# A change to a kernel

A Trainium2 kernel in raw Bass for eight cores. Each change is traced through the code before it is run; then its result is given, and at the end why.

## The inputs

From the reference program:

~~~python
kernel_name = 'mk_recurrent_d2_jaxref_1024_9b3c95'
~~~

The reference program's inputs, by name, type and shape, before any split over the cores:

~~~text
L0_attn_x: float32 [8, 4096, 1024]
L0_attn_Wk: float32 [1024, 1024]
L0_attn_Wv: float32 [1024, 1024]
L0_attn_Wr: float32 [1024, 1024]
L0_attn_Wo: float32 [1024, 1024]
L0_attn_time_decay: float32 [1024]
L0_attn_time_first: float32 [1024]
L0_ffn_w_gate: int32 [3072, 1024]
L0_ffn_w_up: int32 [3072, 1024]
L0_ffn_w_down: int32 [1024, 3072]
L1_attn_guidance_trajectories: float32 [512, 1024]
L1_ffn_weight: float32 [1024, 1024]
~~~

## The kernel

This version passes the check below. Parts that the changes do not touch are left out, as marked.

~~~python
import contextlib
import numpy as np
import ml_dtypes
import concourse.bass as bass
import concourse.mybir as mybir
from concourse.bass_utils import run_bass_kernel_spmd
F32 = mybir.dt.float32
BF16 = mybir.dt.bfloat16
I32 = mybir.dt.int32
AF = mybir.ActivationFunctionType
ALU = mybir.AluOpType
AX = mybir.AxisListType.X
S, D, HID, G = 4096, 1024, 3072, 512
T = 512
NT = T // 128
NCH = S // T
DB = D // 128
HB = HID // 128
GB = G // 128
NU = 28
NR = 4
XO = 8
KVR_BANKS = (6, 7, 0, 1, 2, 3)
def _r(t, pat, **kw):
    return t.rearrange(pat, **kw)
def window_weights():
    W = 8
    def pw(s, k):
        if s - W + k < 0 or s < 1:
            return 0.0
        w = min(s, W)
        j = k - (W - w)
        return 0.1 + 0.9 * j / (w - 1) if w > 1 else 0.1
    mcat = np.zeros((128, 256), np.float64)
    mfirst = np.zeros((128, 128), np.float64)
    for s in range(128):
        for k in range(W):
            j = s - W + 1 + k
            if j >= 0:
                mcat[j, s] = pw(128 + s, k)
                mfirst[j, s] = pw(s, k)
            else:
                mcat[128 + j, 128 + s] = pw(128 + s, k)
    return mcat.astype(np.float32), mfirst.astype(np.float32)
def build_fused():
    nc = bass.Bass("TRN2", target_bir_lowering=False)
    def dram(name, shape, dt, kind="ExternalInput"):
        return nc.dram_tensor(name, shape, dt, kind=kind).ap()
    x_in = dram("x", [S, D], F32)
    w_kvr = dram("w_kvr", [8, 128, 3072], F32)
    w_gu = dram("w_gu", [12, 128, 4096], I32)
    w_o = dram("w_o", [2, 128, 4096], F32)
    w_d = dram("w_d", [6, 128, 4096], I32)
    td_c = dram("td_c", [128, DB], F32)
    tf_c = dram("tf_c", [128, DB], F32)
    guid_d = dram("guid", [G, D], F32)
    wlT_d = dram("wlT", [D, D], F32)
    ident_d = dram("ident", [128, 128], BF16)
    mcat_d = dram("mcat", [128, 256], F32)
    mfirst_d = dram("mfirst", [128, 128], F32)
    ones_d = dram("ones", [128, 128], F32)
    out_d = dram("out", [S, D], F32, "ExternalOutput")
    b_kvr = dram("b_kvr", [8, 128, 3072], BF16, "Internal")
    b_gu = dram("b_gu", [12, 128, 4096], BF16, "Internal")
    b_o = dram("b_o", [2, 128, 4096], BF16, "Internal")
    b_d = dram("b_d", [6, 128, 4096], BF16, "Internal")
    es = contextlib.ExitStack()
    sbt = lambda name, shape, dt: es.enter_context(nc.sbuf_tensor(name, shape, dt))
    ring = [sbt("ring%d" % i, [128, 4096], BF16) for i in range(NR)]
    xbuf = [sbt("xa", [128, NT, D], F32), sbt("xb", [128, NT, D], F32)]
    xn0T = sbt("xn0T", [128, DB, T], BF16)
    kc = [sbt("kc%d" % i, [128, T], BF16) for i in range(2)]
    kvs = sbt("kvs", [128, 8, T], BF16)
    trs = sbt("trs", [128, DB, T], BF16)
    zs = [sbt("zs%d" % i, [128, T], F32) for i in range(2)]
    wkv = [sbt("wkv%d" % i, [128, T], BF16) for i in range(2)]
    h_sb = sbt("h", [128, HB, T], BF16)
    sgt = [sbt("sgt%d" % i, [128, T], BF16) for i in range(2)]
    g0 = [sbt("g0_%d" % i, [128, T], BF16) for i in range(2)]
    t1 = [sbt("t1_%d" % i, [128, T], BF16) for i in range(2)]
    xnt = [sbt("xnt%d" % i, [128, D], BF16) for i in range(2)]
    xn1T = sbt("xn1T", [128, DB, XO + T], BF16)
    eT = sbt("eT", [128, DB, T], BF16)
    dif = sbt("dif", [128, 5, D], BF16)
    exps = [sbt("exp%d" % i, [128, G], BF16) for i in range(2)]
    gwT = sbt("gwT", [128, GB, 128], BF16)
# ... lines 87 to 119 left out
    rsum = sbt("rsum", [128, 2], F32)
    gn2 = sbt("gn2", [128, GB], F32)
    ginv = sbt("ginv", [128, GB], F32)
    aw = sbt("aw", [128, DB], F32)
    awsum = sbt("awsum", [128, 1], F32)
    scaleB = sbt("scaleB", [128, 1], F32)
    rscB = sbt("rscB", [128, 1], F32)
    stmp = sbt("stmp", [128, 1], F32)
    ps = es.enter_context(nc.psum_tensor("ps", [128, 8, 512], F32))
    pt = [es_bank for es_bank in (ps[:, 4, :].bitcast(BF16), ps[:, 5, :].bitcast(BF16))]
    names = ["ident", "consts", "wl_in", "gu_in", "xin00", "xin01", "xin02", "xin03", "xin10", "xin11", "xin12", "xin13",
             "cl0", "cl1", "cl2", "cl3", "ld0", "ld1", "ld2", "ld3", "wb0", "wb1", "wb2", "wb3", "st0", "st1",
             "x0_tp", "x1_tp", "e_tp", "k_mm", "v_mm", "r_mm", "gate_mm", "up_mm", "o_mm", "du_mm", "dn_mm",
             "den_mm", "dots_mm", "gw_mm", "num_mm", "f1_mm", "g_tp", "tot_mm",
             "apre", "k_ev", "th_ev", "x0_ev", "x1_ev", "m2_a", "w_a", "sg_a", "exp_a", "g1_a", "s_ev", "g0_a",
             "gsq_a", "abs_a", "gt_ev",
             "dpre", "bs0_d", "bn0_d", "ap0_d", "t1_d", "x1_d", "bs1_d", "bn1_d", "ap1_d", "col_d", "kv_d",
             "e_d", "dif_ev", "den_d", "mc_d", "rs_d", "mg_d", "gw_ev", "tg_d", "h_d", "scan_d", "wkv_d", "out_d",
             "gnrm_d", "asum_d", "scl_d", "wp_d", "wl_d",
             "ppre", "pstep", "r0_p", "r1_p", "mag_p", "st_p", "x2_p", "ginv_p"]
    q = {n: es.enter_context(nc.semaphore(n)) for n in names}
    xin = [[q["xin%d%d" % (b, j)] for j in range(NT)] for b in range(2)]
    cl = [q["cl%d" % i] for i in range(NR)]
    ld = [q["ld%d" % i] for i in range(NR)]
    wb = [q["wb%d" % i] for i in range(NR)]
    st = [q["st0"], q["st1"]]
    def unit_bf(u):
        if u < 8:
            return b_kvr[u], 3072
        if u < 20:
            return b_gu[u - 8], 4096
        if u in (20, 24):
            return b_o[(u - 20) // 4], 4096
        return b_d[u - 21 if u < 24 else u - 22], 4096
    def unit_in(u):
        if u < 8:
            return w_kvr[u]
        if u < 20:
            return w_gu[u - 8]
        if u in (20, 24):
            return w_o[(u - 20) // 4]
        return w_d[u - 21 if u < 24 else u - 22]
    BF_FROM = (2, 3, 3, 4)
    def wait_landed(e, c, u):
        s = u % NR
        if c < BF_FROM[s]:
            e.wait_ge(cl[s], 16 * (7 * c + u // NR + 1))
        else:
            e.wait_ge(ld[s], 16 * (7 * (c - BF_FROM[s]) + u // NR + 1))
    def wait_written_back(e, c, u):
        s = u % NR
        if c == BF_FROM[s] - 1 and u >= NR:
            e.wait_ge(wb[s], 16 * (u // NR))
        elif c == BF_FROM[s] and u < NR:
            e.wait_ge(wb[s], 16 * 7)
    def wait_consumed(e, n):
        c, u = n // NU, n % NU
        if u < 8:
            e.wait_ge(q["r_mm"], 8 * c + u + 1)
        elif u < 20:
            e.wait_ge(q["up_mm"], 24 * c + 2 * (u - 8) + 2)
        elif u == 20 or u == 24:
            e.wait_ge(q["o_mm"], 8 * c + u - 16)
        elif u == 23 or u == 27:
            e.wait_ge(q["dn_mm"], 8 * c + u - 19)
        else:
            e.wait_ge(q["du_mm"], 4 * c + (u - 20 if u < 24 else u - 22))
    def xtile(c, j):
        return xbuf[c % 2][:, j, :]
    xn1_flat = _r(xn1T[:], "p b t -> p (b t)").bitcast(F32)
    eT_flat = _r(eT[:], "p b t -> p (b t)").bitcast(F32)
    dif_flat = _r(dif[:], "p a d -> p (a d)").bitcast(F32)
    guid_st = [tg[0][:], tg[1][:], xn1_flat[:, 0:D], xn1_flat[:, D:2 * D]]
    wl_st = [xbuf[1][:, j, :] for j in range(NT)] + [eT_flat[:, 0:D], eT_flat[:, D:2 * D],
                                                     dif_flat[:, 0:D], dif_flat[:, D:2 * D]]
    def sp(e):
        def load_x(c, j):
            r0 = c * T + j * 128
            e.dma_start(out=xtile(c, j), in_=x_in[r0:r0 + 128, :]).then_inc(xin[c % 2][j], 16)
        def store(t):
            e.wait_ge(q["x2_p"], t + 1)
            e.dma_start(out=out_d[t * 128:(t + 1) * 128, :], in_=tg[t % 2][:]).then_inc(st[t % 2], 16)
        def write_back(c, u):
            if 0 <= c and c == BF_FROM[u % NR] - 1:
                dst, cols = unit_bf(u)
                wait_landed(e, c, u)
                e.dma_start(out=dst, in_=ring[u % NR][:, 0:cols]).then_inc(wb[u % NR], 16)
# ... lines 207 to 236 left out
    def pool(e):
        steps = [0]
        def fence(ins):
            ins.then_inc(q["pstep"], 1)
            steps[0] += 1
            e.wait_ge(q["pstep"], steps[0])
        def rsqrt(dst, v, n, done):
            y, a = py_[:, 0:n], pa_[:, 0:n]
            fence(e.tensor_tensor(y, v, mhalf[:, 0:n], ALU.pow))
            fence(e.tensor_tensor(a, y, y, ALU.mult))
            fence(e.tensor_tensor(a, a, v, ALU.mult))
            fence(e.tensor_scalar(a, a, -0.5, 1.5, ALU.mult, ALU.add))
            ins = e.tensor_tensor(dst, y, a, ALU.mult)
            if done is None:
                fence(ins)
            else:
                ins.then_inc(q[done], 1)
        def cast(c, u):
            s = u % NR
            if c >= min(NCH, BF_FROM[s]):
                return
            _, cols = unit_bf(u)
            wait_consumed(e, c * NU + u - NR)
            wait_written_back(e, c, u)
            e.dma_start(out=ring[s][:, 0:cols], in_=unit_in(u)).then_inc(cl[s], 16)
        def first_cast(u):
            e.dma_start(out=ring[u][:, 0:3072], in_=unit_in(u)).then_inc(cl[u], 16)
        def ln0_rstd(c, j):
            e.wait_ge(q["bn0_d"], 4 * c + j + 1)
            fence(e.tensor_scalar(pv_[:, 0:1], mv0[:, j, 1:2], 1e-5, None, ALU.add))
            rsqrt(rstd0[:, j:j + 1], pv_[:, 0:1], 1, "r0_p")
        def ln1_rstd(c, j):
            e.wait_ge(q["bn1_d"], 4 * c + j + 1)
            fence(e.tensor_scalar(pv_[:, 0:1], mv1[:, j, 1:2], 1e-5, None, ALU.add))
            rsqrt(rstd1[:, j:j + 1], pv_[:, 0:1], 1, "r1_p")
        def window_stats(c):
            if c > 0:
                e.wait_ge(q["den_mm"], c)
                e.wait_ge(q["mg_d"], 4 * c)
                e.tensor_copy(w5[:, 0:1], w5[:, NT:NT + 1])
            e.wait_ge(q["m2_a"], 4 * (c + 1))
# ... lines 278 to 287 left out
        def last_add(c, i):
            t = 4 * c + i
            e.wait_ge(q["tg_d"], t + 1)
            e.tensor_tensor(tg[t % 2][:], tg[t % 2][:], xtile(c, i), ALU.add).then_inc(q["x2_p"], 1)
        def guidance_norms():
            e.wait_ge(q["gsq_a"], 4)
            fence(e.tensor_scalar(pv_[:], gn2[:], 1e-16, None, ALU.max))
            rsqrt(ginv[:], pv_[:], GB, "ginv_p")
# ... lines 296 to 299 left out
        for j in range(NT):
            ln0_rstd(0, j)
            if j > 0:
                first_cast(j)
        for c in range(NCH):
            for u in range(NU):
                if c > 0:
# ... lines 307 to 309 left out
                    elif u == 5:
                        window_stats(c - 1)
                    elif u >= 10 and u < 20 and u % 3 == 1:
                        last_add(c - 1, (u - 10) // 3)
                elif u == 10:
                    guidance_norms()
                if u == 20 and c + 1 < NCH:
                    for j in range(NT):
                        ln0_rstd(c + 1, j)
                cast(c + (u + NR) // NU, (u + NR) % NU)
        for j in range(NT):
            ln1_rstd(NCH - 1, j)
        window_stats(NCH - 1)
        for i in range(NT):
            last_add(NCH - 1, i)
    def pe(e):
        def flip(bank, src, done):
            for b in range(DB):
                m = e.transpose(pt[bank][:, b * 128:(b + 1) * 128], src(b), identb[:])
            m.then_inc(q[done], 1)
        def x0_flip(c, j):
            e.wait_ge(q["ap0_d"], 4 * c + j + 1)
            if j >= 2:
                e.wait_ge(q["x0_ev"], 4 * c + j - 1)
            elif c == 1:
                e.wait_ge(q["scl_d"], 3)
                e.wait_ge(q["gt_ev"], 4)
            elif c > 1:
                e.wait_ge(q["gw_ev"], 4 * (c - 2) + j + 3)
            flip(j % 2, lambda b: xnt[j % 2][:, b * 128:(b + 1) * 128], "x0_tp")
        def x1_flip(c, j):
            e.wait_ge(q["ap1_d"], 4 * c + j + 1)
            if j >= 2:
                e.wait_ge(q["x1_ev"], 4 * c + j - 1)
            elif c + 1 < NCH:
                e.wait_ge(q["x0_ev"], 4 * (c + 1) + j + 3)
            else:
                e.wait_ge(q["gw_ev"], 4 * (c - 1) + j + 3)
            flip(j % 2, lambda b: xnt[j % 2][:, b * 128:(b + 1) * 128], "x1_tp")
        def e_flip(c, j):
            e.wait_ge(q["e_d"], 4 * c + j + 1)
            if j >= 2:
                e.wait_ge(q["dif_ev"], 4 * c + j - 1)
            else:
                e.wait_ge(q["x1_ev"], 4 * c + j + 3)
            flip(j % 2, lambda b: eT[:, b, j * 128:(j + 1) * 128], "e_tp")
        def den(c):
            e.wait_ge(q["w_a"], c + 1)
            e.wait_ge(q["dif_ev"], 4 * c + 4)
            o = ps[:, 5, 0:NT]
            if c == 0:
                e.matmul(o[:, 0:1], mfirst[:], w5[:, 1:2], start=True, stop=True)
                e.matmul(o[:, 1:NT], mcat[:, 0:128], w5[:, 2:NT + 1], start=True, stop=False)
                m = e.matmul(o[:, 1:NT], mcat[:, 128:256], w5[:, 1:NT], start=False, stop=True)
            else:
                e.matmul(o, mcat[:, 0:128], w5[:, 1:NT + 1], start=True, stop=False)
                m = e.matmul(o, mcat[:, 128:256], w5[:, 0:NT], start=False, stop=True)
            m.then_inc(q["den_mm"], 1)
        def dots(c, i):
            if i == 0:
                e.wait_ge(q["dif_ev"], 4 * c + 4)
            elif i == 1:
                e.wait_ge(q["den_d"], 2 * c + 1)
            else:
                e.wait_ge(q["gw_ev"], 4 * c + i - 1)
            for b in range(DB):
                m = e.matmul(ps[:, 4 + i % 2, :], eT[:, b, i * 128:(i + 1) * 128], guid_nT[:, b, :],
                             start=(b == 0), stop=(b == DB - 1))
            m.then_inc(q["dots_mm"], 1)
        def f1(c, i, bank):
            t = 4 * c + i
            if bank == 6:
                if i > 0:
                    e.wait_ge(q["tg_d"], t)
                else:
                    e.wait_ge(q["k_ev"], 8 * (c + 1) + 7)
                    e.wait_ge(q["kv_d"], 8 * (c + 1) + 7)
            elif i >= 2:
                e.wait_ge(q["g1_a"], t - 1)
            if c == 0 and i == 0:
                e.wait_ge(q["wl_d"], 8)
            e.wait_ge(q["x1_ev"], t + 1)
            for b in range(DB):
                for h2 in range(2):
                    m = e.matmul(ps[:, bank + h2, :], xn1T[:, b, XO + i * 128:XO + (i + 1) * 128],
                                 wl_tern[:, b, h2 * 512:(h2 + 1) * 512], start=(b == 0), stop=(b == DB - 1))
            m.then_inc(q["f1_mm"], 1)
        def gws(c, i):
            t = 4 * c + i
            e.wait_ge(q["mg_d"], t + 1)
            for gi in range(GB):
                o = ps[:, 4 + i % 2, gi * 128:(gi + 1) * 128]
                m = e.matmul(o, exps[t % 2][:, gi * 128:(gi + 1) * 128], mg[t % 2][:, 0:128],
                             start=True, stop=(t == 0))
                if t > 0:
                    m = e.matmul(o, exps[1 - t % 2][:, gi * 128:(gi + 1) * 128],
                                 mg[1 - t % 2][:, 128:256], start=False, stop=True)
            m.then_inc(q["gw_mm"], 1)
        def num(c, i, own):
            t = 4 * c + i
            if own:
                if i > 0:
                    e.wait_ge(q["tg_d"], t)
                else:
                    e.wait_ge(q["s_ev"], 8 * (c + 1))
            else:
                e.wait_ge(q["g1_a"], t + 1)
            e.wait_ge(q["mc_d"], t + 1)
            for h2 in range(2):
                e.matmul(ps[:, 6 + h2, :], mc[t % 2][:, 0:128], dif[:, t % 5, h2 * 512:(h2 + 1) * 512],
                         start=True, stop=False)
            if t > 0:
                for h2 in range(2):
                    e.matmul(ps[0:32, 6 + h2, :], mc[1 - t % 2][:, 128:160],
                             dif[:, (t - 1) % 5, h2 * 512:(h2 + 1) * 512], start=False, stop=False)
            e.wait_ge(q["gw_ev"], t + 1)
            for gi in range(GB):
                for h2 in range(2):
                    m = e.matmul(ps[:, 6 + h2, :], gwT[:, gi, :], guidb[:, gi, h2 * 512:(h2 + 1) * 512],
                                 start=False, stop=(gi == GB - 1))
            m.then_inc(q["num_mm"], 1)
        def kvr(c):
            if c == NCH:
                for j in range(NT):
                    x1_flip(c - 1, j)
                f1(c - 1, 0, 0)
                for j in range(NT):
                    e_flip(c - 1, j)
                f1(c - 1, 1, 2)
                return
            e.wait_ge(q["x0_ev"], 4 * c + 4)
            for eb in range(DB):
                wait_landed(e, c, eb)
                wv = ring[eb % NR][:, 0:3072].rearrange("p (k i e) -> p k i e", k=3, i=DB)
                for k, done, evicted in ((0, "k_mm", "k_ev"), (1, "v_mm", "kv_d"), (2, "r_mm", "th_ev")):
                    n = 3 * eb + k
                    if n >= 6:
                        e.wait_ge(q[evicted], 8 * c + eb - 1)
                    elif c > 0 and n < 2:
                        e.wait_ge(q["s_ev"], 8 * c - 1 + n)
                    elif c > 0:
                        e.wait_ge(q["g0_a"], 8 * (c - 1) + 4 + n - 1)
                    for i in range(DB):
                        m = e.matmul(ps[:, KVR_BANKS[n % 6], :], wv[:, k, i, :], xn0T[:, i, :],
                                     start=(i == 0), stop=(i == DB - 1))
                    m.then_inc(q[done], 1)
                if c > 0:
                    if eb < 2:
                        x1_flip(c - 1, 2 * eb)
                        x1_flip(c - 1, 2 * eb + 1)
                    elif eb < 4:
                        e_flip(c - 1, 2 * eb - 4)
                        e_flip(c - 1, 2 * eb - 3)
        def ug(c):
            if c == NCH:
                L = c - 1
                den(L)
                dots(L, 0)
                dots(L, 1)
                gws(L, 0)
                num(L, 0, True)
                f1(L, 2, 0)
                dots(L, 2)
                gws(L, 1)
                num(L, 1, True)
# ... lines 475 to 481 left out
            for hb in range(HB):
# ... lines 483 to 485 left out
                wv = ring[u % NR][:].rearrange("p (b k i e) -> p b k i e", b=2, k=2, i=DB)
                for k, done, evicted in ((0, "gate_mm", "sg_a"), (1, "up_mm", "h_d")):
                    if hb >= 2:
                        e.wait_ge(q[evicted], 24 * c + hb - 1)
                    elif hb == 0 and k == 0:
                        e.wait_ge(q["th_ev"], 8 * c + 7)
                    elif hb == 0:
                        e.wait_ge(q["k_ev"], 8 * c + 8)
                    elif k == 0:
                        e.wait_ge(q["kv_d"], 8 * c + 8)
                    else:
                        e.wait_ge(q["th_ev"], 8 * c + 8)
                    for i in range(DB):
# ... lines 499 to 527 left out
        def od(c):
            for h2 in range(2):
                u = 20 + 4 * h2
                wait_landed(e, c, u)
                if h2 == 0:
                    e.wait_ge(q["out_d"], 8 * c + 8)
                wv = ring[u % NR][:].rearrange("p (i e) -> p i e", i=DB)
                for j in range(NT):
# ... lines 536 to 538 left out
                    elif c > 0:
                        e.wait_ge(q["tg_d"], 4 * c)
                    else:
                        e.wait_ge(q["kv_d"], 7)
                        e.wait_ge(q["k_ev"], 7)
                    for i in range(DB):
                        m = e.matmul(ps[:, 6 + j % 2, :], trs[:, i, j * 128:(j + 1) * 128], wv[:, i, :],
                                     start=(i == 0), stop=(i == DB - 1))
                    m.then_inc(q["o_mm"], 1)
                if h2 == 0:
                    e.wait_ge(q["h_d"], 24 * c + 24)
                elif c + 1 < NCH:
                    x0_flip(c + 1, 3)
                for v in range(3):
# ... lines 553 to 555 left out
                    for j in range(NT):
                        if v == 0 and h2 == 1:
                            e.wait_ge(q["g0_a"], 8 * c + j + 1)
                        for b in range(8):
                            m = e.matmul(ps[:, j, :], h_sb[:, 8 * v + b, j * 128:(j + 1) * 128], wv[:, b, :],
                                         start=(v == 0 and b == 0), stop=(v == 2 and b == 7))
                        if v == 2:
                            m.then_inc(q["dn_mm"], 1)
                        elif j == NT - 1:
                            m.then_inc(q["du_mm"], 1)
                    if h2 == 0 and c + 1 < NCH:
                        x0_flip(c + 1, v)
        e.wait_ge(q["ident"], 16)
        for j in range(NT):
            x0_flip(0, j)
        for c in range(NCH + 1):
            kvr(c)
            ug(c)
            if c < NCH:
                od(c)
    def dve(e):
        def ln0_stats(c, j):
            e.wait_ge(xin[c % 2][j], 16 * (c // 2 + 1))
            e.bn_stats(bst0[:, j, 0:6], xtile(c, j)[:, 0:512])
            e.bn_stats(bst0[:, j, 6:12], xtile(c, j)[:, 512:1024]).then_inc(q["bs0_d"], 1)
            e.wait_ge(q["bs0_d"], 4 * c + j + 1)
            e.bn_aggr(mv0[:, j, :], bst0[:, j, :]).then_inc(q["bn0_d"], 1)
        def ln0_apply(c, j):
            if j >= 2:
                e.wait_ge(q["x0_tp"], 4 * c + j - 1)
            elif c == 1:
                e.wait_ge(q["g_tp"], 4)
            elif c > 1:
                e.wait_ge(q["x1_tp"], 4 * (c - 2) + j + 3)
            e.wait_ge(q["r0_p"], 4 * c + j + 1)
            e.tensor_scalar(xnt[j % 2][:], xtile(c, j), mv0[:, j, 0:1], rstd0[:, j:j + 1],
                            ALU.subtract, ALU.mult).then_inc(q["ap0_d"], 1)
        def residual(c, h2, j):
            n = 8 * c + 4 * h2 + j
            half = slice(h2 * 512, (h2 + 1) * 512)
            e.wait_ge(q["g0_a"], n + 1)
            e.wait_ge(q["s_ev"], n + 1)
            e.tensor_tensor(t1[j % 2][:], kvs[:, 4 * h2 + j, :], g0[j % 2][:], ALU.mult).then_inc(q["t1_d"], 1)
            e.wait_ge(q["t1_d"], n + 1)
            e.tensor_tensor(xtile(c, j)[:, half], xtile(c, j)[:, half], t1[j % 2][:], ALU.add
                            ).then_inc(q["x1_d"], 1)
            e.wait_ge(q["x1_d"], n + 1)
            e.bn_stats(bst1[:, j, 6 * h2:6 * h2 + 6], xtile(c, j)[:, half]).then_inc(q["bs1_d"], 1)
            if h2 == 1:
                e.wait_ge(q["bs1_d"], n + 1)
                e.bn_aggr(mv1[:, j, :], bst1[:, j, :]).then_inc(q["bn1_d"], 1)
        def ln1_apply(c, j):
            if j >= 2:
                e.wait_ge(q["x1_tp"], 4 * c + j - 1)
            elif c + 1 < NCH:
                e.wait_ge(q["x0_tp"], 4 * (c + 1) + j + 3)
            e.wait_ge(q["r1_p"], 4 * c + j + 1)
            e.tensor_scalar(xnt[j % 2][:], xtile(c, j), mv1[:, j, 0:1], rstd1[:, j:j + 1],
                            ALU.subtract, ALU.mult).then_inc(q["ap1_d"], 1)
        def diffs(c, j):
            e.wait_ge(q["x1_ev"], 4 * c + j + 1)
            a = XO + j * 128
            e.tensor_tensor(eT[:, :, j * 128:(j + 1) * 128], xn1T[:, :, a:a + 128], xn1T[:, :, a - 1:a + 127],
                            ALU.subtract).then_inc(q["e_d"], 1)
        def dif_evict(c, j):
            t = 4 * c + j
            e.wait_ge(q["e_tp"], t + 1)
            e.tensor_copy(dif[:, t % 5, :], pt[j % 2]).then_inc(q["dif_ev"], 1)
        def kv(c, eb):
            e.wait_ge(q["k_ev"], 8 * c + eb + 1)
            e.wait_ge(q["v_mm"], 8 * c + eb + 1)
            e.tensor_tensor(kvs[:, eb, :], ps[:, KVR_BANKS[(3 * eb + 1) % 6], :], kc[eb % 2][:], ALU.mult
                            ).then_inc(q["kv_d"], 1)
        def recur(c, eb):
            n = 8 * c + eb
            z = zs[eb % 2]
            e.wait_ge(q["kv_d"], n + 1)
            e.tensor_tensor_scan(z[:], dec[:, eb:eb + 1].broadcast_to([128, T]), kvs[:, eb, :],
                                 zcarry[:, eb:eb + 1], ALU.mult, ALU.add).then_inc(q["scan_d"], 1)
            e.wait_ge(q["scan_d"], n + 1)
            e.scalar_tensor_tensor(wkv[eb % 2][:, 0:1], kvs[:, eb, 0:1], eu[:, eb:eb + 1], zcarry[:, eb:eb + 1],
                                   ALU.mult, ALU.add)
            e.scalar_tensor_tensor(wkv[eb % 2][:, 1:T], kvs[:, eb, 1:T], eu[:, eb:eb + 1], z[:, 0:T - 1],
                                   ALU.mult, ALU.add).then_inc(q["wkv_d"], 1)
            e.wait_ge(q["wkv_d"], n + 1)
            e.tensor_copy(zcarry[:, eb:eb + 1], z[:, T - 1:T])
            e.wait_ge(q["th_ev"], n + 1)
            e.scalar_tensor_tensor(trs[:, eb, :], trs[:, eb, :], 1.0, wkv[eb % 2][:], ALU.add, ALU.mult
                                   ).then_inc(q["out_d"], 1)
        def window_matrix(c, i):
            t = 4 * c + i
            e.wait_ge(q["st_p"], c + 1)
            if t >= 2:
                e.wait_ge(q["num_mm"], t)
            if t == 0:
                e.tensor_scalar(mc[0][:, 128:160], mcat[:, 128:160], c1s[:, 0:1], None, ALU.mult)
                e.tensor_scalar(mc[0][:, 0:128], mfirst[:], c1s[:, 0:1], None, ALU.mult).then_inc(q["mc_d"], 1)
            else:
                e.tensor_scalar(mc[t % 2][:], mcat[:, 0:160], c1s[:, i:i + 1], None, ALU.mult).then_inc(q["mc_d"], 1)
        def softmax_matrix(c, i):
            t = 4 * c + i
            e.wait_ge(q["exp_a"], t + 1)
            e.reciprocal(rsum[:, t % 2:t % 2 + 1], sume[:, t % 2:t % 2 + 1]).then_inc(q["rs_d"], 1)
            e.wait_ge(q["rs_d"], t + 1)
            if t >= 2:
                e.wait_ge(q["gw_mm"], t)
            r, c2 = rsum[:, t % 2:t % 2 + 1], c2s[:, i:i + 1]
            if t == 0:
                e.tensor_scalar(mg[0][:, 128:256], mcat[:, 128:256], r, c2, ALU.mult, ALU.mult)
                e.tensor_scalar(mg[0][:, 0:128], mfirst[:], r, c2, ALU.mult, ALU.mult).then_inc(q["mg_d"], 1)
            else:
                e.tensor_scalar(mg[t % 2][:], mcat[:], r, c2, ALU.mult, ALU.mult).then_inc(q["mg_d"], 1)
        def gw_evict(c, i):
            t = 4 * c + i
            e.wait_ge(q["gw_mm"], t + 1)
            if t > 0:
                e.wait_ge(q["num_mm"], t)
            e.tensor_copy(gwT[:], ps[:, 4 + i % 2, :].rearrange("p (g t) -> p g t", g=GB)).then_inc(q["gw_ev"], 1)
        def window_sum(c):
            e.wait_ge(q["den_mm"], c + 1)
            e.tensor_scalar_max(rden[:], ps[:, 5, 0:NT], 1e-8).then_inc(q["den_d"], 1)
            e.wait_ge(q["den_d"], 2 * c + 1)
            e.reciprocal(rden[:], rden[:]).then_inc(q["den_d"], 1)
        def trajectory(c, i):
            t = 4 * c + i
            e.wait_ge(q["num_mm"], t + 1)
            e.wait_ge(q["g1_a"], t + 1)
            e.wait_ge(q["den_d"], 2 * c + 2)
            if t >= 2:
                e.wait_ge(st[t % 2], 16 * (t // 2))
            e.scalar_tensor_tensor(tg[t % 2][:], _r(ps[:, 6:8, :], "p a b -> p (a b)"), rden[:, i:i + 1], g1[:],
                                   ALU.mult, ALU.mult).then_inc(q["tg_d"], 1)
        def kvr(c):
            if c > 0:
                L = c - 1
                if L > 0:
                    e.tensor_copy(xn1T[:, :, XO - 1:XO], xn1T[:, :, XO + T - 1:XO + T]).then_inc(q["col_d"], 1)
                for j in range(3):
                    residual(L, 1, j)
                ln1_apply(L, 0)
                residual(L, 1, 3)
                ln1_apply(L, 1)
            if c == NCH:
                ln1_apply(L, 2)
                ln1_apply(L, 3)
                for j in range(NT):
                    diffs(L, j)
                for j in range(NT):
                    dif_evict(L, j)
                return
            if c == 0:
                for eb in range(DB):
                    kv(c, eb)
                return
            kv(c, 0)
            ln1_apply(L, 2)
            ln1_apply(L, 3)
            diffs(L, 0)
            diffs(L, 1)
            kv(c, 1)
            diffs(L, 2)
            diffs(L, 3)
            kv(c, 2)
            dif_evict(L, 0)
            dif_evict(L, 1)
            kv(c, 3)
            dif_evict(L, 2)
            dif_evict(L, 3)
            for eb in range(4, DB):
                kv(c, eb)
        def ug(c):
            L = c - 1
            if c == NCH:
                window_matrix(L, 0)
                window_sum(L)
                for i in range(NT):
                    softmax_matrix(L, i)
                    gw_evict(L, i)
                    if i + 1 < NT:
                        window_matrix(L, i + 1)
                    trajectory(L, i)
                return
            for hb in range(HB):
                n = 24 * c + hb
                e.wait_ge(q["sg_a"], n + 1)
                e.wait_ge(q["up_mm"], n + 1)
                e.tensor_tensor(h_sb[:, hb, :], ps[:, (2 * hb + 1) % 4, :], sgt[hb % 2][:], ALU.mult
                                ).then_inc(q["h_d"], 1)
                if hb % 2 == 0 and hb < 16:
                    recur(c, hb // 2)
                if c > 0:
                    i, at = hb // 6, hb % 6
                    if hb == 0:
                        window_sum(L)
                    if at == 0:
                        window_matrix(L, i)
                    elif at == 1:
                        softmax_matrix(L, i)
                    elif at == 3:
                        gw_evict(L, i)
                    elif at == 4:
                        trajectory(L, i)
                else:
                    prep(hb)
        def prep(hb):
            if 6 <= hb < 10:
# ... lines 762 to 768 left out
                else:
                    e.wait_ge(q["x0_tp"], gi + 3)
                e.tensor_scalar(xnt[gi % 2][:], guid_st[gi], ginv[:, gi:gi + 1], None, ALU.mult
                                ).then_inc(q["gnrm_d"], 1)
# ... lines 773 to 785 left out
            elif hb >= 16:
# ... lines 787 to 790 left out
                e.tensor_scalar(wl_tern[:, i, :], wl_st[i], rscB[:, 0:1], 0.5, ALU.mult, ALU.is_gt)
                e.tensor_scalar(xnt[i % 2][:], wl_st[i], rscB[:, 0:1], -0.5, ALU.mult, ALU.is_lt).then_inc(q["wp_d"], 1)
                e.wait_ge(q["wp_d"], i + 1)
                e.tensor_tensor(wl_tern[:, i, :], wl_tern[:, i, :], xnt[i % 2][:], ALU.subtract).then_inc(q["wl_d"], 1)
        def od(c):
            if c + 1 < NCH:
                ln0_stats(c + 1, 0)
                ln0_stats(c + 1, 1)
# ... lines 799 to 804 left out
            residual(c, 0, 1)
            if c + 1 < NCH:
                ln0_apply(c + 1, 3)
            residual(c, 0, 2)
# ... lines 809 to 813 left out
        for j in range(NT):
            ln0_apply(0, j)
        for c in range(NCH + 1):
            kvr(c)
            if c == 0:
                e.wait_ge(q["apre"], 2)
                e.wait_ge(q["consts"], 80)
            ug(c)
            if c < NCH:
                od(c)
    def act(e):
        def x0_evict(c, j):
            e.wait_ge(q["x0_tp"], 4 * c + j + 1)
            e.copy(xn0T[:, :, j * 128:(j + 1) * 128], _r(pt[j % 2], "p (i t) -> p i t", i=DB)
                   ).then_inc(q["x0_ev"], 1)
        def x1_evict(c, j):
            e.wait_ge(q["x1_tp"], 4 * c + j + 1)
            if j == 3 and c > 0:
                e.wait_ge(q["col_d"], c)
            a = XO + j * 128
            e.copy(xn1T[:, :, a:a + 128], _r(pt[j % 2], "p (i t) -> p i t", i=DB)).then_inc(q["x1_ev"], 1)
        def square(c, j):
            t = 4 * c + j
            e.wait_ge(q["dif_ev"], t + 1)
            if j == 0 and c > 0:
                e.wait_ge(q["st_p"], c)
                e.wait_ge(q["tg_d"], 4 * c)
            if t > 0:
                e.wait_ge(q["m2_a"], t)
            e.activation(g1[:], dif[:, t % 5, :], AF.Square, accum_out=m2[:, j:j + 1]).then_inc(q["m2_a"], 1)
        def weights(c):
            e.wait_ge(q["mag_p"], c + 1)
            e.activation(w5[:, 1:NT + 1], mag[:], AF.Tanh, scale=2.0).then_inc(q["w_a"], 1)
        def softmax_exp(c, i):
            t = 4 * c + i
            e.wait_ge(q["dots_mm"], t + 1)
            e.wait_ge(q["st_p"], c + 1)
            if t >= 2:
                e.wait_ge(q["gw_mm"], t)
                e.wait_ge(q["rs_d"], t - 1)
            e.activation(exps[t % 2][:], ps[:, 4 + i % 2, :], AF.Exp, scale=esc[:, i:i + 1],
                         accum_out=sume[:, t % 2:t % 2 + 1]).then_inc(q["exp_a"], 1)
        def gate1(c, i, bank):
            t = 4 * c + i
            e.wait_ge(q["f1_mm"], t + 1)
            if i > 0:
                e.wait_ge(q["tg_d"], t)
            else:
                e.wait_ge(q["m2_a"], 4 * c + 4)
            e.activation(g1[:], _r(ps[:, bank:bank + 2, :], "p a b -> p (a b)"), AF.Silu, scale=scaleB[:, 0:1]
                         ).then_inc(q["g1_a"], 1)
        def down_gate(c, h2, j):
            n = 8 * c + 4 * h2 + j
            e.wait_ge(q["dn_mm"], n + 1)
            if n >= 2:
                e.wait_ge(q["t1_d"], n - 1)
            e.activation(g0[j % 2][:], ps[:, j, :], AF.Silu, scale=1.0 / 16129.0).then_inc(q["g0_a"], 1)
        def attn_evict(c, h2, j):
            n = 8 * c + 4 * h2 + j
            e.wait_ge(q["o_mm"], n + 1)
            e.activation(kvs[:, 4 * h2 + j, :], ps[:, 6 + j % 2, :], AF.Copy, scale=0.5).then_inc(q["s_ev"], 1)
        def kvr(c):
            L = c - 1
            if c == NCH:
                for j in range(NT):
                    x1_evict(L, j)
                for j in range(NT):
                    square(L, j)
                weights(L)
                return
            for eb in range(DB):
                n = 8 * c + eb
                e.wait_ge(q["k_mm"], n + 1)
                if n >= 2:
                    e.wait_ge(q["kv_d"], n - 1)
                e.copy(kc[eb % 2][:], ps[:, KVR_BANKS[3 * eb % 6], :]).then_inc(q["k_ev"], 1)
                e.wait_ge(q["r_mm"], n + 1)
                if eb == 0 and c > 0:
                    e.wait_ge(q["o_mm"], 8 * c)
                e.activation(trs[:, eb, :], ps[:, KVR_BANKS[(3 * eb + 2) % 6], :], AF.Tanh, scale=0.5
                             ).then_inc(q["th_ev"], 1)
                if c > 0:
                    if eb < 2:
                        x1_evict(L, 2 * eb)
                        x1_evict(L, 2 * eb + 1)
                    elif 3 <= eb < 5:
                        square(L, 2 * eb - 6)
                        square(L, 2 * eb - 5)
                    elif eb == 6:
                        weights(L)
        def ug(c):
            L = c - 1
            if c == NCH:
                gate1(L, 0, 0)
                softmax_exp(L, 0)
                softmax_exp(L, 1)
                gate1(L, 1, 2)
                softmax_exp(L, 2)
                gate1(L, 2, 0)
                softmax_exp(L, 3)
                gate1(L, 3, 2)
                return
            for hb in range(HB):
                n = 24 * c + hb
                if c > 0:
                    if hb % 6 == 1:
                        softmax_exp(L, hb // 6)
                    elif hb % 6 == 2:
                        gate1(L, hb // 6, 6)
                else:
                    prep(hb)
                e.wait_ge(q["gate_mm"], n + 1)
                if n >= 2:
                    e.wait_ge(q["h_d"], n - 1)
                e.activation(sgt[hb % 2][:], ps[:, 2 * hb % 4, :], AF.Silu, scale=1.0 / 127.0
                             ).then_inc(q["sg_a"], 1)
        def prep(hb):
            if 2 <= hb < 6:
                k = hb - 2
                if k == 0:
                    e.wait_ge(q["gu_in"], 16 * GB)
                else:
                    e.wait_ge(q["gsq_a"], k)
                e.activation(g1[:], guid_st[k], AF.Square, accum_out=gn2[:, k:k + 1]).then_inc(q["gsq_a"], 1)
            elif 6 <= hb < 14:
                k = hb - 6
                if k == 0:
                    e.wait_ge(q["wl_in"], 16 * DB)
                    e.wait_ge(q["gsq_a"], 4)
                else:
                    e.wait_ge(q["abs_a"], k)
                e.activation(g1[:], wl_st[k], AF.Abs, accum_out=aw[:, k:k + 1]).then_inc(q["abs_a"], 1)
# ... lines 946 to 990 left out
    def blocks(w, dt):
        w = np.asarray(w, dt)
        o, i = w.shape
        return w.reshape(o // 128, 128, i // 128, 128).transpose(0, 3, 2, 1)
    def halves(w, dt):
        w = np.asarray(w, dt)
        o, i = w.shape
        return w.reshape(2, o // 2, i // 128, 128).transpose(0, 3, 2, 1)
# ... lines 999 to 1015 left out
_NC_CACHE = {}
def kernel(**inputs):
    x = np.asarray(inputs["L0_attn_x"], np.float32)
    B = x.shape[0]
# ... lines 1020 to 1031 left out
~~~

## The check

Each version is built for the chip and then run in the instruction-level simulator with its race detector on. The run must end, and the outputs must be finite and agree with the reference within bounds. A version can fail by a data race, a semaphore race, a deadlock, NaN or inf, wrong values, a read of memory that it has not written, or a refusal by the build. The simulator fills memory that was never written with NaN and refuses most reads of bytes that still belong to an earlier tile.

## Change 1, to the kernel above

~~~diff
--- before.py
+++ after.py
@@ -64,6 +64,7 @@
     b_gu = dram("b_gu", [12, 128, 4096], BF16, "Internal")
     b_o = dram("b_o", [2, 128, 4096], BF16, "Internal")
     b_d = dram("b_d", [6, 128, 4096], BF16, "Internal")
+    row_d = dram("row", [1, D], BF16, "Internal")
     es = contextlib.ExitStack()
     sbt = lambda name, shape, dt: es.enter_context(nc.sbuf_tensor(name, shape, dt))
     ring = [sbt("ring%d" % i, [128, 4096], BF16) for i in range(NR)]
@@ -129,12 +130,12 @@
     pt = [es_bank for es_bank in (ps[:, 4, :].bitcast(BF16), ps[:, 5, :].bitcast(BF16))]
     names = ["ident", "consts", "wl_in", "gu_in", "xin00", "xin01", "xin02", "xin03", "xin10", "xin11", "xin12", "xin13",
              "cl0", "cl1", "cl2", "cl3", "ld0", "ld1", "ld2", "ld3", "wb0", "wb1", "wb2", "wb3", "st0", "st1",
-             "x0_tp", "x1_tp", "e_tp", "k_mm", "v_mm", "r_mm", "gate_mm", "up_mm", "o_mm", "du_mm", "dn_mm",
+             "x0_tp", "x1_tp", "sh0", "sh1", "cr0", "cr1", "row", "k_mm", "v_mm", "r_mm", "gate_mm", "up_mm", "o_mm", "du_mm", "dn_mm",
              "den_mm", "dots_mm", "gw_mm", "num_mm", "f1_mm", "g_tp", "tot_mm",
              "apre", "k_ev", "th_ev", "x0_ev", "x1_ev", "m2_a", "w_a", "sg_a", "exp_a", "g1_a", "s_ev", "g0_a",
              "gsq_a", "abs_a", "gt_ev",
              "dpre", "bs0_d", "bn0_d", "ap0_d", "t1_d", "x1_d", "bs1_d", "bn1_d", "ap1_d", "col_d", "kv_d",
-             "e_d", "dif_ev", "den_d", "mc_d", "rs_d", "mg_d", "gw_ev", "tg_d", "h_d", "scan_d", "wkv_d", "out_d",
+             "row0_d", "e_d", "dif_d", "den_d", "mc_d", "rs_d", "mg_d", "gw_ev", "tg_d", "h_d", "scan_d", "wkv_d", "out_d",
              "gnrm_d", "asum_d", "scl_d", "wp_d", "wl_d",
              "ppre", "pstep", "r0_p", "r1_p", "mag_p", "st_p", "x2_p", "ginv_p"]
     q = {n: es.enter_context(nc.semaphore(n)) for n in names}
@@ -143,6 +144,8 @@
     ld = [q["ld%d" % i] for i in range(NR)]
     wb = [q["wb%d" % i] for i in range(NR)]
     st = [q["st0"], q["st1"]]
+    sh = [q["sh0"], q["sh1"]]
+    cr = [q["cr0"], q["cr1"]]
     def unit_bf(u):
         if u < 8:
             return b_kvr[u], 3072
@@ -346,16 +349,9 @@
             else:
                 e.wait_ge(q["gw_ev"], 4 * (c - 1) + j + 3)
             flip(j % 2, lambda b: xnt[j % 2][:, b * 128:(b + 1) * 128], "x1_tp")
-        def e_flip(c, j):
-            e.wait_ge(q["e_d"], 4 * c + j + 1)
-            if j >= 2:
-                e.wait_ge(q["dif_ev"], 4 * c + j - 1)
-            else:
-                e.wait_ge(q["x1_ev"], 4 * c + j + 3)
-            flip(j % 2, lambda b: eT[:, b, j * 128:(j + 1) * 128], "e_tp")
         def den(c):
             e.wait_ge(q["w_a"], c + 1)
-            e.wait_ge(q["dif_ev"], 4 * c + 4)
+            e.wait_ge(q["x1_ev"], 4 * c + 4)
             o = ps[:, 5, 0:NT]
             if c == 0:
                 e.matmul(o[:, 0:1], mfirst[:], w5[:, 1:2], start=True, stop=True)
@@ -367,7 +363,8 @@
             m.then_inc(q["den_mm"], 1)
         def dots(c, i):
             if i == 0:
-                e.wait_ge(q["dif_ev"], 4 * c + 4)
+                e.wait_ge(q["x1_ev"], 4 * c + 4)
+                e.wait_ge(q["e_d"], 4 * c + 4)
             elif i == 1:
                 e.wait_ge(q["den_d"], 2 * c + 1)
             else:
@@ -433,8 +430,6 @@
                 for j in range(NT):
                     x1_flip(c - 1, j)
                 f1(c - 1, 0, 0)
-                for j in range(NT):
-                    e_flip(c - 1, j)
                 f1(c - 1, 1, 2)
                 return
             e.wait_ge(q["x0_ev"], 4 * c + 4)
@@ -454,12 +449,11 @@
                                      start=(i == 0), stop=(i == DB - 1))
                     m.then_inc(q[done], 1)
                 if c > 0:
-                    if eb < 2:
-                        x1_flip(c - 1, 2 * eb)
-                        x1_flip(c - 1, 2 * eb + 1)
-                    elif eb < 4:
-                        e_flip(c - 1, 2 * eb - 4)
-                        e_flip(c - 1, 2 * eb - 3)
+                    if eb == 0:
+                        x1_flip(c - 1, 0)
+                        x1_flip(c - 1, 1)
+                    elif eb < 3:
+                        x1_flip(c - 1, eb + 1)
         def ug(c):
             if c == NCH:
                 L = c - 1
@@ -587,6 +581,7 @@
                 e.wait_ge(q["g_tp"], 4)
             elif c > 1:
                 e.wait_ge(q["x1_tp"], 4 * (c - 2) + j + 3)
+                e.wait_ge(cr[j], 16 * 2 * (c - 1))
             e.wait_ge(q["r0_p"], 4 * c + j + 1)
             e.tensor_scalar(xnt[j % 2][:], xtile(c, j), mv0[:, j, 0:1], rstd0[:, j:j + 1],
                             ALU.subtract, ALU.mult).then_inc(q["ap0_d"], 1)
@@ -607,6 +602,8 @@
         def ln1_apply(c, j):
             if j >= 2:
                 e.wait_ge(q["x1_tp"], 4 * c + j - 1)
+                e.wait_ge(q["dif_d"], 4 * c + j - 1)
+                e.wait_ge(cr[j % 2], 16 * (2 * c + 1))
             elif c + 1 < NCH:
                 e.wait_ge(q["x0_tp"], 4 * (c + 1) + j + 3)
             e.wait_ge(q["r1_p"], 4 * c + j + 1)
@@ -617,10 +614,16 @@
             a = XO + j * 128
             e.tensor_tensor(eT[:, :, j * 128:(j + 1) * 128], xn1T[:, :, a:a + 128], xn1T[:, :, a - 1:a + 127],
                             ALU.subtract).then_inc(q["e_d"], 1)
-        def dif_evict(c, j):
+        def token_diffs(c, j):
             t = 4 * c + j
-            e.wait_ge(q["e_tp"], t + 1)
-            e.tensor_copy(dif[:, t % 5, :], pt[j % 2]).then_inc(q["dif_ev"], 1)
+            e.wait_ge(sh[j % 2], 32 * (2 * c + j // 2 + 1))
+            if j > 0:
+                e.wait_ge(cr[(j - 1) % 2], 16 * (2 * c + (j - 1) // 2 + 1))
+            elif c > 0:
+                e.wait_ge(q["row"], 16 * c)
+            else:
+                e.wait_ge(q["row0_d"], 1)
+            e.tensor_tensor(dif[:, t % 5, :], xnt[j % 2][:], dif[:, t % 5, :], ALU.subtract).then_inc(q["dif_d"], 1)
         def kv(c, eb):
             e.wait_ge(q["k_ev"], 8 * c + eb + 1)
             e.wait_ge(q["v_mm"], 8 * c + eb + 1)
@@ -690,37 +693,41 @@
                 L = c - 1
                 if L > 0:
                     e.tensor_copy(xn1T[:, :, XO - 1:XO], xn1T[:, :, XO + T - 1:XO + T]).then_inc(q["col_d"], 1)
+                else:
+                    e.memset(dif[0:1, 0, :], 0.0).then_inc(q["row0_d"], 1)
                 for j in range(3):
                     residual(L, 1, j)
                 ln1_apply(L, 0)
                 residual(L, 1, 3)
                 ln1_apply(L, 1)
             if c == NCH:
+                token_diffs(L, 0)
                 ln1_apply(L, 2)
+                token_diffs(L, 1)
                 ln1_apply(L, 3)
+                token_diffs(L, 2)
+                token_diffs(L, 3)
                 for j in range(NT):
                     diffs(L, j)
-                for j in range(NT):
-                    dif_evict(L, j)
                 return
             if c == 0:
                 for eb in range(DB):
                     kv(c, eb)
                 return
             kv(c, 0)
+            token_diffs(L, 0)
             ln1_apply(L, 2)
+            token_diffs(L, 1)
             ln1_apply(L, 3)
+            kv(c, 1)
             diffs(L, 0)
             diffs(L, 1)
-            kv(c, 1)
+            kv(c, 2)
+            token_diffs(L, 2)
+            token_diffs(L, 3)
             diffs(L, 2)
+            kv(c, 3)
             diffs(L, 3)
-            kv(c, 2)
-            dif_evict(L, 0)
-            dif_evict(L, 1)
-            kv(c, 3)
-            dif_evict(L, 2)
-            dif_evict(L, 3)
             for eb in range(4, DB):
                 kv(c, eb)
         def ug(c):
@@ -832,9 +839,27 @@
                 e.wait_ge(q["col_d"], c)
             a = XO + j * 128
             e.copy(xn1T[:, :, a:a + 128], _r(pt[j % 2], "p (i t) -> p i t", i=DB)).then_inc(q["x1_ev"], 1)
+        def shift(c, j):
+            t = 4 * c + j
+            if t >= 5:
+                e.wait_ge(q["num_mm"], t - 3)
+            if j == 0 and c > 0:
+                e.wait_ge(cr[1], 16 * 2 * c)
+                e.dma_start(out=dif[0:1, t % 5, :], in_=row_d).then_inc(q["row"], 16)
+            e.wait_ge(q["ap1_d"], t + 1)
+            e.dma_start(out=dif[1:113, t % 5, :], in_=xnt[j % 2][0:112, :]).then_inc(sh[j % 2], 16)
+            e.dma_start(out=dif[113:128, t % 5, :], in_=xnt[j % 2][112:127, :]).then_inc(sh[j % 2], 16)
+            if j < 3:
+                if t >= 4:
+                    e.wait_ge(q["num_mm"], t - 2)
+                e.dma_start(out=dif[0:1, (t + 1) % 5, :], in_=xnt[j % 2][127:128, :]).then_inc(cr[j % 2], 16)
+            elif c + 1 < NCH:
+                if c > 0:
+                    e.wait_ge(q["row"], 16 * c)
+                e.dma_start(out=row_d, in_=xnt[j % 2][127:128, :]).then_inc(cr[j % 2], 16)
         def square(c, j):
             t = 4 * c + j
-            e.wait_ge(q["dif_ev"], t + 1)
+            e.wait_ge(q["dif_d"], t + 1)
             if j == 0 and c > 0:
                 e.wait_ge(q["st_p"], c)
                 e.wait_ge(q["tg_d"], 4 * c)
@@ -876,6 +901,7 @@
             L = c - 1
             if c == NCH:
                 for j in range(NT):
+                    shift(L, j)
                     x1_evict(L, j)
                 for j in range(NT):
                     square(L, j)
@@ -893,9 +919,14 @@
                 e.activation(trs[:, eb, :], ps[:, KVR_BANKS[(3 * eb + 2) % 6], :], AF.Tanh, scale=0.5
                              ).then_inc(q["th_ev"], 1)
                 if c > 0:
-                    if eb < 2:
-                        x1_evict(L, 2 * eb)
-                        x1_evict(L, 2 * eb + 1)
+                    if eb == 0:
+                        shift(L, 0)
+                        shift(L, 1)
+                        x1_evict(L, 0)
+                        x1_evict(L, 1)
+                    elif eb < 3:
+                        shift(L, eb + 1)
+                        x1_evict(L, eb + 1)
                     elif 3 <= eb < 5:
                         square(L, 2 * eb - 6)
                         square(L, 2 * eb - 5)
~~~

### Trace

1. The diff, hunk by hunk.
   - A DRAM tensor `row_d` [1, D] BF16 is added.
   - Semaphores `e_tp` and `dif_ev` go; `sh0`, `sh1`, `cr0`, `cr1`, `row`, `row0_d`, `dif_d` come.
   - PE: `e_flip` is removed; `den` and `dots` wait on `x1_ev` (`dots` also on `e_d`); x1 flips move to eb 0, 1, 2.
   - DVE: `ln0_apply` and `ln1_apply` gain waits on `cr`/`dif_d`; `dif_evict` becomes `token_diffs`; `kvr` is reordered; a memset of `dif[0:1, 0, :]` is added.
   - ACT: `shift` issues DMAs from `xnt` to `dif` and through `row_d`; `square` waits on `dif_d`.

2. Operands. `dif[1:113]` takes 112 rows, `dif[113:128]` takes 15 from `xnt[112:127]`; together they place row p-1 at row p. All DMAs are BF16 to BF16 between SBUF and DRAM from ACT, so no cast is involved. `token_diffs` has inputs and output starting at partition 0. The values match the old path: the old one transposed differences of the same BF16 values, and chunk 0 still subtracts zero at row 0. SBUF does not grow.

3. Who fills row 0 of `dif`? For t=0 the memset, awaited by `row0_d` ≥ 1. For j=1..3 the carry from tile j-1: j=1 waits `cr0` ≥ 16*(2c+1), j=2 waits `cr1` ≥ 16*(2c+1), j=3 waits `cr0` ≥ 16*(2c+2). For j=0, c>0 the `row` DMA, one per chunk, awaited at 16*c. Each count equals all increments issued up to that point, so every byte is written before its read.

4. Can `sh` be met by mixed increments? Tile j posts 2*16. `sh0` after tile (c,2) is 32*(2c+2), the awaited value. Tile (c,2) is shifted only after `ap1_d` 4c+3, whose `ln1_apply` waited `dif_d` ≥ 4c+1, so tile 0's full 32 had arrived. The Trainium skill warns about two in-flight DMAs on one semaphore, but here only their full sum is used. Likewise `cr0` for (c,2) follows a wait for (c,0), and `cr1` for (c+1,1) follows ACT's `e.wait_ge(cr[1], 16 * 2 * c)` in `shift(c+1,0)`. Closed.

5. Slot reuse in `dif`, five slots. The shift into t%5 meets readers num(t-5) and num(t-4); `num_mm` ≥ t-3 covers both. The carry into (t+1)%5 meets num(t-4) and num(t-3); `num_mm` ≥ t-2 covers them. At t=5: shift needs 2, carry needs 3, and four nums ran in `ug(1)`. At t=30: carry needs 28, exactly those finished by `ug(7)`. Earlier `square` reads precede num through `m2_a`, `st_p` and `mc_d`. The staging use of `dif` as `wl_st[6]`, `wl_st[7]` ended in DVE prep, before `ap1_d` 1.

6. Deadlock? Middle chunk: PE runs eb 0 and flips 0, 1. ACT copies k(0), shifts 0, 1 and evicts 0, 1. DVE does kv(0), `token_diffs` 0, `ln1_apply` 2 (`x1_tp`, `dif_d`, `cr0` all available), `token_diffs` 1, `ln1_apply` 3. PE eb 1 then flips 2; eb 2 needs `kv_d` 8c+1, given by kv(0). ACT eb 2 shifts 3, after which kv(2) and `token_diffs` 3 have what they need. In kvr(8) ACT alternates shift and evict while DVE interleaves `token_diffs` with `ln1_apply`; no cycle appears.

7. PSUM banks 4 and 5. `den` writes bank 5 after `x1_ev` 4c+4, past the last eviction; `dots(0)` writes bank 4 after the same. The removed `dif_ev` wait protected `pt` reads that no longer exist. `dots` needs all of `eT`, and `e_d` 4c+4 supplies that.

8. `row_d` itself: the write in `shift(c,3)` waits `row` ≥ 16*c, so the previous read is over; the read in `shift(c+1,0)` waits `cr1` ≥ 32*(c+1), so the write has landed. Closed.

9. Who protects `xnt` from being overwritten under a DMA read? The `sh` reads end before `token_diffs`, which DVE itself waits for. The carry of tile 2 is awaited by `token_diffs(c,3)`. The tile-3 DMA, `out=row_d, in_=xnt[j % 2][127:128, :]`, reads `xnt[1]` and posts `cr1`. `token_diffs` in that chunk never waits for it. The next overwrite of `xnt[1]` is normally `ln0_apply(c+2,1)`, with the new `e.wait_ge(cr[j], 16 * 2 * (c - 1))`: for chunk 0 that is c=2, wait 32, right; for chunk 5 it is c=7, wait 192, right.

10. Does chunk 6 have such an overwrite? Its row DMA is issued, since 6+1 < 8, and raises `cr1` to 224. `ln0_apply(8,1)` does not exist. The next writer of `xnt[1]` is `ln1_apply(7,1)` in DVE `kvr(8)`. There j < 2 skips the `dif_d`/`cr` waits, and `elif c + 1 < NCH` is false for c=7, so only `r1_p` 30 is awaited.

11. Could 224 on `cr1` be observed indirectly? Its only waiters near there are `shift(7,0)` on ACT (224) and later `ln1_apply(7,3)` and `token_diffs(7,2)` (240). `shift(7,0)` comes in ACT's `kvr(8)`, after all `down_gate` and `attn_evict` work that feeds `residual` and `r1_p`; nothing DVE needs for `ln1_apply(7,1)` follows that wait. `token_diffs(7,0)`, which waits `row` 112 and would carry the order, stands after `ln1_apply(7,1)`. PE and Pool do not wait on `cr1`, and the hidden unchanged lines cannot name it. Later ACT instructions are no evidence either: the Trainium skill's DMA page gives the completion semaphore as the ordering available for a DMA. The DMA's read of `xnt[1]` row 127 and the DVE write are therefore unordered.

12. Is the matching hole present for `xnt[0]`? No: `ln1_apply(7,0)` follows `token_diffs(6,3)`, which waited `cr0` ≥ 16*14. The x1 flip of (6,3) is closed by `x1_ev` in `diffs(6,3)`.

13. Weighing. Values, counts, slots and progress hold. The one fault is the chunk-6 row DMA against `ln1_apply(7,1)`. In time they lie nearly a chunk apart, so the data would probably come out right, but no wait joins them; a detector that goes by synchronization reports it on any schedule, while one that goes by actual overlap would not. The forecast is a data race, found on the last chunk's first normalizations.

Verdict before the run: it fails with a data race (chance of passing: 27 in 100).

### Result

The version failed with a data race.

~~~text
RaceCondition: Single-core race (core 0)
WRITE(xnt1) without proper synchronization with prior op READ(xnt1) that updates cr1 to 224, but this WRITE only waited on cr1 >= 208. The prior op is SDMA packets on HWDGE queue of Activation (qActDynamicHW) engines 0 (#90 on engine 0).
Prior Instruction I-16417 : ACT DMACopy out=[dt.bfloat16@row_set:[[1024, 1], [1, 1024]]] in=[dt.bfloat16@xnt1_set+130048:[[1024, 1], [1, 1024]]] queue=qActDynamicHW mode=Copy oob_is_err=True cce_op=AluOpType.bypass single_packet=False ant_dge_precooked=True  update:S[cr1]+=16
Current Instruction I-14623 : DVE TensorScalarPtr out=[dt.bfloat16@xnt1_set:[[1024, 128], [1, 1024]]] in=[dt.float32@xb_set+1024:[[4096, 128], [1, 1024]], dt.float32@mv1_set+2:[[8, 128], [1, 1]], dt.float32@rstd1_set+1:[[4, 128], [1, 1]]] op0=AluOpType.subtract reverse0=False op1=AluOpType.mult reverse1=False apply_transpose=False is_tensor_scalar_addr=False is_scalar_tensor_tensor=False is_tensor_tensor_scan=False negate_second_output=False  update:S[ap1_d]++1
~~~

## Trying a fix

Steps 9 to 11 found this fault. Prior `DMACopy` to `row` is `shift(6,3)`, raising `cr1` to 224; current `TensorScalarPtr`, with `mv1_set+2` and `xb`, is `ln1_apply(7,1)`, whose DVE last waited for 208 at chunk 6. A repair must make DVE wait for `cr1` 224 before that write.

~~~diff
--- before.py
+++ after.py
@@ -607,4 +607,6 @@
             elif c + 1 < NCH:
                 e.wait_ge(q["x0_tp"], 4 * (c + 1) + j + 3)
+            else:
+                e.wait_ge(cr[j], 16 * 2 * c)
             e.wait_ge(q["r1_p"], 4 * c + j + 1)
             e.tensor_scalar(xnt[j % 2][:], xtile(c, j), mv1[:, j, 0:1], rstd1[:, j:j + 1],
~~~

The new branch runs only for c=7, j=0 and 1, and asks for 224. By chunk 6 each of `cr0` and `cr1` has received 14 increments of 16, and all those DMAs are issued in ACT `kvr(7)`, so no cycle forms. The increments of chunk 7 come only after these writes through `ap1_d`. The remaining risk is a second fault in the final `kvr(8)` or `ug(8)`, which the run had not finished; recounting its slots and waits finds none. Chance of passing: 89 in 100.

The patched version passed the check.

The run confirms that the new wait closes the reported race and that no later fault stood behind it; the patched version was not run on a chip. The patch cures the fault and keeps the whole change. Its `cr0` wait for j=0 adds nothing, since `token_diffs(6,3)` had that count. The forecast's "all those DMAs are issued in ACT `kvr(7)`" is false: the 14 increments are spread over `kvr(1)` to `kvr(7)`. Its "A repair must make DVE wait for `cr1` 224" is too strict. A wait for `row` 112 before the write would carry the same order, since `shift(7,0)` issues that DMA only after its own wait for `cr1` 224.

## Why change 1 failed

The deciding rule is in the Trainium skill's DMA page: a DMA's completion semaphore is its ordering, so a compute write to the DMA's source is safe once it is ordered after the full count, by its own wait or through a chain of waits, and here nothing else ordered it. Before the change only PE read `xnt` across engines here, and `diffs(6,3)` closed the last such read through `x1_ev`. A chip thus has no guarantee without the wait, but the accesses lie far apart, and whether harm occurs there was not tested.

The trace in hindsight. The forecast was right, by the real cause; steps 9 to 11 decided it. The run of the patched version bears them out.

Step 3 is false in "Each count equals all increments issued up to that point". At `token_diffs(c,1)` the DVE has already run `ln1_apply(c,2)`, so `shift(c,2)` may have issued its carry, making 16*(2c+2) issued against 16*(2c+1) awaited. It is harmless, because `ln1_apply(c,2)` had already waited for 16*(2c+1). The same holds for `cr1` at `token_diffs(c,2)` in chunks 0 to 6: `shift(c,3)` may have issued its `row_d` write, and `ln1_apply(c,3)` had already waited for the count.

Step 2 is false in "between SBUF and DRAM": the two shift DMAs and the carries of tiles 0 to 2 go from `xnt` to `dif`, both in SBUF, and only the two `row_d` DMAs touch DRAM. Its conclusion that no cast is involved still holds, since all of them are BF16.

Step 11's claim about `down_gate` and `attn_evict` partly rests on left-out ACT lines. The result settles step 13's doubt about the detector: it judges by waits.

To carry over. When a later chunk's instruction carries the wait that protects a buffer read by a DMA, check the last chunks, where that instruction no longer exists, and find who overwrites the buffer instead.
